# A hand-synchronised two-gate graph-attention layer: layer norm and projections in split float32r, then a tiled adjacency pass with ring buffers over five engines

A Trainium2 kernel in raw Bass, reviewed for correctness before it was run.

## The reference

~~~python
import numpy as np
import jax
import jax.numpy as jnp
def _softmax(x, axis=-1):
    return jax.nn.softmax(x, axis=axis)
def _gelu(x):
    return jax.nn.gelu(x, approximate=True)
def _silu(x):
    return jax.nn.silu(x)
def _sigmoid(x):
    return jax.nn.sigmoid(x)
def _layernorm(x, axis=-1, eps=1e-05):
    m = jnp.mean(x, axis=axis, keepdims=True)
    v = jnp.var(x, axis=axis, keepdims=True)
    return (x - m) / jnp.sqrt(v + eps)
def _scatter_add(tgt, idx, src, axis=0):
    return tgt.at[idx].add(src)
def _segment_sum(src, seg, n):
    return jax.ops.segment_sum(src, seg, n)
kernel_name = 'mk_adj_preln_d1_adj_r2_63244f'
def setup_inputs(seed: int=0):
    np.random.seed(seed)
    _w = jnp.asarray
    def _rec_inputs():
        import jax
        import jax.numpy as jnp
        _gk = jax.random.key(seed)
        x = -0.0005963 + 1.001 * jax.random.normal(jax.random.fold_in(_gk, 1), (4096, 256), jnp.float32)
        _w = (1.0 + jnp.arange(4096, dtype=jnp.float32)) ** (-0.5)
        _w = _w / _w.mean()
        _pij = jnp.clip(0.00195312 * _w[:, None] * _w[None, :], 0.0, 1.0)
        _a = jax.random.uniform(jax.random.fold_in(_gk, 2), (4096, 4096)) < _pij
        _af = _a.astype(jnp.float32)
        adj = _af
        return (x, adj)
    x, adj = _rec_inputs()
    def _L0_gnn_setup():
        import jax, jax.numpy as jnp
        import numpy as np
        N = 3072
        D_IN = 256
        D_OUT = 256
        DENSITY = 0.005
        key = jax.random.key(seed)
        ks = jax.random.split(key, 12)
        x = jax.random.normal(ks[0], (N, D_IN), dtype=jnp.float32)
        adj_a = (jax.random.uniform(ks[1], (N, N)) < DENSITY).astype(jnp.float32)
        adj_b = (jax.random.uniform(ks[2], (N, N)) < DENSITY).astype(jnp.float32)
        W_sa = jax.random.normal(ks[3], (D_IN, D_OUT), dtype=jnp.float32) * (1.414 / np.sqrt(D_IN + D_OUT))
        a_sa = jax.random.normal(ks[4], (1, 2 * D_OUT), dtype=jnp.float32) * (1.414 / np.sqrt(1 + 2 * D_OUT))
        stdv = 1.0 / np.sqrt(D_OUT)
        W_gcnb = jax.random.uniform(ks[5], (D_IN, D_OUT), minval=-stdv, maxval=stdv, dtype=jnp.float32)
        b_gcnb = jax.random.uniform(ks[6], (D_OUT,), minval=-stdv, maxval=stdv, dtype=jnp.float32)
        s = 1.0 / np.sqrt(2 * D_IN)
        Wa = jax.random.uniform(ks[7], (1, 2 * D_IN), minval=-s, maxval=s, dtype=jnp.float32)
        ba = jax.random.uniform(ks[8], (1,), minval=-s, maxval=s, dtype=jnp.float32)
        Wb = jax.random.uniform(ks[9], (1, 2 * D_IN), minval=-s, maxval=s, dtype=jnp.float32)
        bb = jax.random.uniform(ks[10], (1,), minval=-s, maxval=s, dtype=jnp.float32)
        return {'x': x, 'adj_a': adj_a, 'adj_b': adj_b, 'W_sa': W_sa, 'a_sa': a_sa, 'W_gcnb': W_gcnb, 'b_gcnb': b_gcnb, 'Wa': Wa, 'ba': ba, 'Wb': Wb, 'bb': bb}
    _L0_gnn_all = _L0_gnn_setup()
    _L0_gnn_in = {k: v for k, v in _L0_gnn_all.items() if k in ('W_sa', 'a_sa', 'W_gcnb', 'b_gcnb', 'Wa', 'ba', 'Wb', 'bb')}
    del _L0_gnn_all
    return {'x': x, 'adj': adj, 'L0_gnn_W_sa': _L0_gnn_in['W_sa'], 'L0_gnn_a_sa': _L0_gnn_in['a_sa'], 'L0_gnn_W_gcnb': _L0_gnn_in['W_gcnb'], 'L0_gnn_b_gcnb': _L0_gnn_in['b_gcnb'], 'L0_gnn_Wa': _L0_gnn_in['Wa'], 'L0_gnn_ba': _L0_gnn_in['ba'], 'L0_gnn_Wb': _L0_gnn_in['Wb'], 'L0_gnn_bb': _L0_gnn_in['bb']}
def reference(x, adj, L0_gnn_W_sa, L0_gnn_a_sa, L0_gnn_W_gcnb, L0_gnn_b_gcnb, L0_gnn_Wa, L0_gnn_ba, L0_gnn_Wb, L0_gnn_bb):
    import jax
    import jax.numpy as jnp
    def _L0_gnn_ref(x, adj_a, adj_b, W_sa, a_sa, W_gcnb, b_gcnb, Wa, ba, Wb, bb):
        import jax, jax.numpy as jnp
        import numpy as np
        N = 3072
        D_IN = 256
        D_OUT = 256
        DENSITY = 0.005
        type_sum_a = adj_a @ x
        type_sum_b = adj_b @ x
        attn_a = jax.nn.sigmoid(jnp.concatenate([type_sum_a, x], axis=1) @ Wa.T + ba)
        attn_b = jax.nn.sigmoid(jnp.concatenate([type_sum_b, x], axis=1) @ Wb.T + bb)
        h = x @ W_sa
        Hd = h.shape[1]
        s_left = h @ a_sa[0, :Hd]
        s_right = h @ a_sa[0, Hd:]
        scores = s_left[:, None] + s_right[None, :]
        e = jnp.where(adj_a != 0, jnp.exp(-jax.nn.leaky_relu(scores, 0.01)), 0.0)
        attn = e / (jnp.sum(e, axis=1, keepdims=True) + 1e-05)
        x_a = attn @ h
        x_b = adj_b @ (x @ W_gcnb) + b_gcnb
        return jax.nn.sigmoid(attn_a * x_a + attn_b * x_b)
    h = jnp.maximum(_layernorm(x, axis=-1), 0.0)
    x = x + _L0_gnn_ref(h, adj, adj, L0_gnn_W_sa, L0_gnn_a_sa, L0_gnn_W_gcnb, L0_gnn_b_gcnb, L0_gnn_Wa, L0_gnn_ba, L0_gnn_Wb, L0_gnn_bb)
    return x
_drawn_inputs = setup_inputs
def setup_inputs(seed=0):
    import zlib
    import numpy as np
    out = dict(_drawn_inputs(seed))
    spreads = {}
    factors = {'L0_gnn_a_sa': 8.0, 'L0_gnn_b_gcnb': 8.0, 'L0_gnn_Wa': 4.358}
    for name, (base, spread) in spreads.items():
        noise = np.random.default_rng([zlib.crc32(name.encode()), seed]).standard_normal(out[name].shape)
        drawn = base * np.exp(spread * noise) if base else spread * noise
        out[name] = jnp.asarray(drawn.astype(out[name].dtype))
    for name, factor in factors.items():
        out[name] = (out[name] * factor).astype(out[name].dtype)
    return out
~~~

## The kernel

A first version; none has passed the check yet.

The kernel normalises x, transposes it and projects it once through both weight matrices. The score vectors and gate vectors ride along as extra columns, and every operand of the projection is split into float32r high and low parts to keep near-fp32 precision. It then streams the transposed adjacency in 512-row groups and builds exp(-leaky_relu) as min(exp(-0.99·l - r), exp(-0.01·r)) with exp(-0.01·l) factored out. Both aggregations accumulate in eight PSUM banks. Explicit semaphores and four-deep rings keep all engines busy, and each group's epilogue overlaps the next group's first units.

~~~python
from contextlib import ExitStack
import numpy as np
import concourse.bass as bass
from concourse import mybir
F32 = mybir.dt.float32
F32R = mybir.dt.float32r
ALU = mybir.AluOpType
ACT = mybir.ActivationFunctionType
AX_X = mybir.AxisListType.X
P = 128
GB = 4
GW = GB * P
SLOPE = 0.01
LN_EPS = 1e-5
DEN_EPS = 1e-5
Z_MIN = -88.0
RING = 4
def build(nc, x, adjt, w_sa, a_sa, w_gcn, b_gcn, w_a, b_a, w_b, b_b, out):
    N, D = x.shape
    NB = N // P
    NG = N // GW
    KC = D // P
    WC = D + 4
    MC = D + 2
    LEAD = 7
    PLEAD = 12
    assert NB % RING == 0 and NB > 2 * PLEAD - RING and D == 2 * P
    sl_dram = nc.dram_tensor("sl_scratch", [NB, P], F32, kind="Internal").ap()
    with ExitStack() as top:
        def sem(name):
            return top.enter_context(nc.semaphore(name))
        def sbuf(stack, name, shape, dt):
            return stack.enter_context(nc.sbuf_tensor(name, shape, dt))
        def psum(stack, name, shape, dt):
            return stack.enter_context(nc.psum_tensor(name, shape, dt))
        feat_hi = sbuf(top, "feat_hi", [P, NB, 2, WC], F32R)
        feat_lo = sbuf(top, "feat_lo", [P, NB, 2, WC], F32R)
        raw = sbuf(top, "raw", [P, RING, GW], F32)
        mask = sbuf(top, "mask", [P, RING, GW], F32R)
        node = sbuf(top, "node", [P, NB, 4], F32)
        neg_r = sbuf(top, "neg_r", [P, NB], F32)
        cap = sbuf(top, "cap", [P, NB], F32)
        cfac = sbuf(top, "cfac", [P, NB], F32)
        bias_bc = sbuf(top, "bias_bc", [P, D], F32)
        gate_b = sbuf(top, "gate_b", [P, 2], F32)
        pa = ExitStack()
        xin = sbuf(pa, "xin", [P, 4, D], F32)
        xn = sbuf(pa, "xn", [P, 2, D], F32)
        xt_hi = sbuf(pa, "xt_hi", [P, 2, KC, P], F32R)
        xt_lo = sbuf(pa, "xt_lo", [P, 2, KC, P], F32R)
        wraw = sbuf(pa, "wraw", [P, KC, 2, WC], F32)
        w_hi = sbuf(pa, "w_hi", [P, KC, 2, WC], F32R)
        w_lo = sbuf(pa, "w_lo", [P, KC, 2, WC], F32R)
        a_bc = sbuf(pa, "a_bc", [P, 2, D], F32)
        wprod = sbuf(pa, "wprod", [P, KC, 2, D], F32)
        ident = sbuf(pa, "ident", [P, P], F32)
        stats = sbuf(pa, "stats", [P, 4, 6], F32)
        mv = sbuf(pa, "mv", [P, 4, 2], F32)
        half = sbuf(pa, "half", [P, 1], F32)
        veps = sbuf(pa, "veps", [P, 4], F32)
        rstd = sbuf(pa, "rstd", [P, 4], F32)
        mr = sbuf(pa, "mr", [P, 4], F32)
        nmr = sbuf(pa, "nmr", [P, 4], F32)
        lcol = sbuf(pa, "lcol", [P, NB], F32)
        lrow = sbuf(pa, "lrow", [NB, P], F32)
        pt = psum(pa, "pt", [P, 2, 512], F32)
        pf = psum(pa, "pf", [P, 2, 2, 512], F32)
        pl = psum(pa, "pl", [P, 512], F32)
        pa.close()
        lbc = sbuf(top, "lbc", [P, NG, GW], F32)
        e = sbuf(top, "e", [P, RING, GW], F32)
        g_hi = sbuf(top, "g_hi", [P, RING, GW], F32R)
        g_lo = sbuf(top, "g_lo", [P, RING, GW], F32R)
        stage = sbuf(top, "stage", [P, GB, 2, WC], F32)
        xres = sbuf(top, "xres", [P, GB, D], F32)
        z = sbuf(top, "z", [P, GB, 2], F32)
        zc = sbuf(top, "zc", [P, GB, 2], F32)
        ez = sbuf(top, "ez", [P, GB, 2], F32)
        ez1 = sbuf(top, "ez1", [P, GB, 2], F32)
        gate = sbuf(top, "gate", [P, GB, 2], F32)
        dn = sbuf(top, "dn", [P, GB], F32)
        dn1 = sbuf(top, "dn1", [P, GB], F32)
        rdn = sbuf(top, "rdn", [P, GB], F32)
        crdn = sbuf(top, "crdn", [P, GB], F32)
        ca = sbuf(top, "ca", [P, GB], F32)
        acc = psum(top, "acc", [P, GB, 2, 512], F32)
        w_in = sem("w_in")
        x_in = [sem("x_in0"), sem("x_in1")]
        const_done = sem("const_done")
        w_zero = sem("w_zero")
        w_step = sem("w_step")
        w_ready = sem("w_ready")
        stat_done = sem("stat_done")
        mv_done = sem("mv_done")
        pow_step = sem("pow_step")
        xn_done = sem("xn_done")
        xt_done = sem("xt_done")
        xhi_done = sem("xhi_done")
        xlo_done = sem("xlo_done")
        feat_done = sem("feat_done")
        fhi_done = sem("fhi_done")
        flo_done = sem("flo_done")
        node_step = sem("node_step")
        node_fac = sem("node_fac")
        l_turned = sem("l_turned")
        l_stored = sem("l_stored")
        l_in = sem("l_in")
        l_in_rest = sem("l_in_rest")
        adj_in = [sem("adj_in0"), sem("adj_in1")]
        mask_done = sem("mask_done")
        exp_done = sem("exp_done")
        g_done = sem("g_done")
        ghi_done = sem("ghi_done")
        glo_done = sem("glo_done")
        mm_done = sem("mm_done")
        acc_done = sem("acc_done")
        acc_free = sem("acc_free")
        gate_step = sem("gate_step")
        gate_exp = sem("gate_exp")
        ep_step = sem("ep_step")
        tanh_done = sem("tanh_done")
        sig_done = sem("sig_done")
        fin_done = sem("fin_done")
        res_in = sem("res_in")
        out_done = sem("out_done")
        passed = {nc.scalar.engine: sem("act_passed"), nc.vector.engine: sem("dve_passed"), nc.gpsimd.engine: sem("pool_passed")}
        def apart(eng):
            eng.sem_inc(passed[eng.engine], 1)
        block = top.enter_context(nc.Block())
        xb = x.rearrange("(b p) d -> p b d", p=P)
        ob = out.rearrange("(b p) d -> p b d", p=P)
        adj_v = adjt.rearrange("u p i -> p u i")
        @block.sync
        def _(sp):
            for bank, w in ((0, w_sa), (1, w_gcn)):
                sp.dma_start(wraw[:, :, bank, 0:D], w.rearrange("(c p) n -> p c n", p=P)).then_inc(w_in, 16)
            sp.dma_start(a_bc[:, :, :].rearrange("p c n -> p (c n)"), a_sa.to_broadcast((P, 2 * D))).then_inc(w_in, 16)
            def load_x(b, s):
                sp.dma_start(xin[:, s:s + 2, :], xb[:, bass.ds(b, 2), :]).then_inc(x_in[s // 2], 16)
            load_x(0, 0)
            load_x(2, 2)
            with nc.allow_non_contiguous_dma(reason="four columns of 256 floats"):
                for col, w in ((0, w_a), (1, w_b)):
                    wv = w.rearrange("o (h c p) -> p (o h) c", p=P, c=KC)
                    for c in range(KC):
                        sp.dma_start(wraw[:, c, 1, D + col:D + col + 1], wv[:, 0:1, c]).then_inc(w_in, 16)
                        sp.dma_start(wraw[:, c, 0, D + 2 + col:D + 3 + col], wv[:, 1:2, c]).then_inc(w_in, 16)
            sp.dma_start(bias_bc[:, :], b_gcn.rearrange("(o n) -> o n", o=1).to_broadcast((P, D))).then_inc(w_in, 16)
            sp.dma_start(gate_b[:, 0:1], b_a.rearrange("(o n) -> o n", o=1).to_broadcast((P, 1))).then_inc(w_in, 16)
            sp.dma_start(gate_b[:, 1:2], b_b.rearrange("(o n) -> o n", o=1).to_broadcast((P, 1))).then_inc(w_in, 16)
            def load_adj(u, s):
                sp.dma_start(raw[:, s:s + 2, :], adj_v[:, bass.ds(u, 2), :]).then_inc(adj_in[s // 2], 16)
            load_adj(0, 0)
            load_adj(2, 2)
            with sp.Fori(1, NB // 4) as m:
                for s in (0, 2):
                    sp.wait_ge(xn_done, m * 4 + (s - 2))
                    load_x(m * 4 + s, s)
            sp.wait_ge(acc_free, GB)
            sp.dma_start(sl_dram, lrow[:, :]).then_inc(l_stored, 16)
            sp.wait_ge(l_stored, 16)
            l_flat = sl_dram.rearrange("(o b) p -> o (b p)", o=1)
            lbc_f = lbc[:, :, :].rearrange("p g i -> p (g i)")
            sp.dma_start(lbc_f[:, 0:GW], l_flat[:, 0:GW].to_broadcast((P, GW))).then_inc(l_in, 16)
            sp.dma_start(lbc_f[:, GW:N], l_flat[:, GW:N].to_broadcast((P, N - GW))).then_inc(l_in_rest, 16)
            sp.dma_start(xres[:, :, :], xb[:, 0:GB, :]).then_inc(res_in, 16)
            def adj_body(u):
                for s in (0, 2):
                    sp.wait_ge(mask_done, u + (s - 2))
                    load_adj(u + s, s)
            with sp.Fori(1, NB // 4) as m:
                adj_body(m * 4)
            with sp.Fori(0, NG - 1) as g:
                for q in range(PLEAD // 4 + 1):
                    adj_body(g * NB + (NB + 4 * q))
                sp.wait_ge(fin_done, g + 1)
                sp.dma_start(ob[:, bass.ds(g * GB, GB), :], xres[:, :, :]).then_inc(out_done, 16)
                sp.wait_ge(out_done, g * 16 + 16)
                sp.dma_start(xres[:, :, :], xb[:, bass.ds(g * GB + GB, GB), :]).then_inc(res_in, 16)
                with sp.Fori(PLEAD // 4 + 1, NB // 4) as m:
                    adj_body(g * NB + m * 4 + NB)
            sp.wait_ge(fin_done, NG)
            sp.dma_start(ob[:, (NG - 1) * GB:NG * GB, :], xres[:, :, :]).then_inc(out_done, 16)
            sp.wait_ge(out_done, NG * 16)
        @block.gpsimd
        def _(pool):
            pool.memset(ident[:, :], 0.0).then_inc(const_done, 1)
            pool.memset(wraw[:, :, 1, D + 2:WC], 0.0).then_inc(w_zero, 1)
            pool.memset(half[:, :], -0.5).then_inc(const_done, 1)
            pool.wait_ge(const_done, 2)
            pool.affine_select(out=ident[:, :], in_=ident[:, :], compare_op=ALU.not_equal, fill=1.0,
                               base=0, pattern=[[-1, P]], channel_multiplier=1).then_inc(const_done, 1)
            def to_rstd(b, s):
                pool.wait_ge(mv_done, b + 1)
                apart(pool)
                pool.tensor_scalar(veps[:, s:s + 1], mv[:, s, 1:2], LN_EPS, None, ALU.add).then_inc(pow_step, 1)
                pool.wait_ge(pow_step, b * 4 + 1)
                pool.tensor_tensor(rstd[:, s:s + 1], veps[:, s:s + 1], half[:, :], ALU.pow).then_inc(pow_step, 1)
                pool.wait_ge(pow_step, b * 4 + 2)
                pool.tensor_tensor(mr[:, s:s + 1], mv[:, s, 0:1], rstd[:, s:s + 1], ALU.mult).then_inc(pow_step, 1)
                pool.wait_ge(pow_step, b * 4 + 3)
                apart(pool)
                pool.tensor_scalar(nmr[:, s:s + 1], mr[:, s:s + 1], -1.0, None, ALU.mult).then_inc(pow_step, 1)
            for b in range(4):
                to_rstd(b, b)
            with pool.Fori(1, NB // 4) as m:
                for s in range(4):
                    pool.wait_ge(xn_done, m * 4 + (s - 3))
                    to_rstd(m * 4 + s, s)
            def to_mask(n, s, first=False):
                if s % 2 == 0:
                    pool.wait_ge(adj_in[s // 2], n * 4 + (16 - 4 * s))
                if not first:
                    pool.wait_ge(mm_done, n - (RING - 1))
                apart(pool)
                pool.tensor_copy(mask[:, s, :], raw[:, s, :]).then_inc(mask_done, 1)
            for n in range(RING):
                to_mask(n, n, True)
            with pool.Fori(1, PLEAD // 4) as m:
                for s in range(4):
                    to_mask(m * 4 + s, s)
            def finish(g):
                pool.wait_ge(tanh_done, g + 1)
                t = stage[:, :, 0, 0:D]
                apart(pool)
                pool.tensor_scalar(t, t, 0.5, 0.5, ALU.mult, ALU.add).then_inc(sig_done, 1)
                pool.wait_ge(sig_done, g + 1)
                pool.wait_ge(res_in, g * 16 + 16)
                pool.tensor_tensor(xres[:, :, :], t, xres[:, :, :], ALU.add).then_inc(fin_done, 1)
            with pool.Fori(0, NG - 1) as g:
                with pool.Fori(PLEAD // 4, NB // 4 + PLEAD // 4) as m:
                    for s in range(4):
                        to_mask(g * NB + m * 4 + s, s)
                finish(g)
            with pool.Fori(PLEAD // 4, NB // 4) as m:
                for s in range(4):
                    to_mask(m * 4 + ((NG - 1) * NB + s), s)
            finish(NG - 1)
        @block.scalar
        def _(act):
            def norm(b, s):
                act.wait_ge(pow_step, b * 4 + 4)
                if not (isinstance(b, int) and b < 2):
                    act.wait_ge(xt_done, b - 1)
                apart(act)
                act.activation(xn[:, s % 2, :], xin[:, s, :], ACT.Identity, bias=nmr[:, s:s + 1],
                               scale=rstd[:, s:s + 1]).then_inc(xn_done, 1)
            def split_x(b, s):
                act.wait_ge(xt_done, b + 1)
                if not (isinstance(b, int) and b < 2):
                    act.wait_ge(feat_done, b - 1)
                act.activation(xt_hi[:, s % 2, :, :], pt[:, s % 2, 0:D].rearrange("p (c n) -> p c n", c=KC),
                               ACT.Relu).then_inc(xhi_done, 1)
            def split_feat(b, s):
                act.wait_ge(feat_done, b + 1)
                apart(act)
                act.activation(feat_hi[:, bass.ds(b, 1), :, :].rearrange("p b t n -> p (b t) n"),
                               pf[:, s % 2, :, 0:WC], ACT.Copy).then_inc(fhi_done, 1)
            norm(0, 0)
            norm(1, 1)
            split_x(0, 0)
            norm(2, 2)
            split_x(1, 1)
            split_feat(0, 0)
            with act.Fori(0, NB // 4 - 1) as m:
                for c in range(1, 5):
                    norm(m * 4 + (c + 2), (c + 2) % 4)
                    split_x(m * 4 + (c + 1), (c + 1) % 4)
                    split_feat(m * 4 + c, c % 4)
            for b in range(NB - 3, NB):
                if b + 2 < NB:
                    norm(b + 2, (b + 2) % 4)
                if b + 1 < NB:
                    split_x(b + 1, (b + 1) % 4)
                split_feat(b, b % 4)
            act.wait_ge(node_step, 1)
            act.activation(cap[:, :], node[:, :, 1], ACT.Exp, scale=-SLOPE).then_inc(node_fac, 1)
            act.activation(cfac[:, :], node[:, :, 0], ACT.Exp, scale=-SLOPE).then_inc(node_fac, 1)
            act.wait_ge(l_turned, 1)
            act.activation(lrow[:, :], pl[0:NB, 0:P], ACT.Copy).then_inc(acc_free, GB)
            def to_exp(n, g, j, s, first=False):
                if not first:
                    act.wait_ge(glo_done, n - (RING - 1))
                apart(act)
                act.activation(e[:, s, :], lbc[:, bass.ds(g, 1), :].rearrange("p g i -> p (g i)"), ACT.Exp,
                               bias=neg_r[:, bass.ds(j, 1)], scale=-(1.0 - SLOPE)).then_inc(exp_done, 1)
            def to_hi(n, s, first=False):
                act.wait_ge(g_done, n + 1)
                if not first:
                    act.wait_ge(mm_done, n - (RING - 1))
                act.activation(g_hi[:, s, :], e[:, s, :], ACT.Copy).then_inc(ghi_done, 1)
            def unit(g, j, s):
                n = g * NB + j
                to_exp(n, g, j, s, first=isinstance(n, int) and n < RING)
                if isinstance(n, int):
                    if n:
                        to_hi(n - 1, (s - 1) % RING, first=n - 1 < RING)
                else:
                    to_hi(n - 1, (s - 1) % RING)
            def move_sums(g):
                act.wait_ge(fin_done, g)
                for ib in range(GB):
                    if ib < GB - 1:
                        act.wait_ge(acc_done, g * (GB - 1) + (ib + 1))
                    else:
                        act.wait_ge(mm_done, g * NB + NB)
                    act.activation(stage[:, ib, :, 0:MC], acc[:, ib, :, 0:MC], ACT.Copy).then_inc(acc_free, 1)
                act.wait_ge(gate_step, g * 9 + 3)
                act.activation(ez[:, :, :], zc[:, :, :], ACT.Exp, scale=-1.0).then_inc(gate_exp, 1)
            def last_sigmoid(g):
                act.wait_ge(ep_step, g * (3 * GB) + 3 * GB)
                t = stage[:, :, 0, 0:D]
                act.activation(t, t, ACT.Tanh, scale=0.5).then_inc(tanh_done, 1)
            act.wait_ge(l_in, 16)
            act.wait_ge(node_step, 2)
            for j in range(LEAD):
                unit(0, j, j % RING)
            act.wait_ge(l_in_rest, 16)
            with act.Fori(0, NG - 1) as g:
                with act.Fori(0, (NB - 1 - LEAD) // 4) as m:
                    for c in range(4):
                        unit(g, m * 4 + (LEAD + c), (LEAD + c) % RING)
                unit(g, NB - 1, (NB - 1) % RING)
                for j in range(3):
                    unit(g + 1, j, j)
                move_sums(g)
                for j in range(3, LEAD):
                    unit(g + 1, j, j % RING)
                last_sigmoid(g)
            with act.Fori(0, (NB - 1 - LEAD) // 4) as m:
                for c in range(4):
                    unit(NG - 1, m * 4 + (LEAD + c), (LEAD + c) % RING)
            unit(NG - 1, NB - 1, (NB - 1) % RING)
            to_hi(NG * NB - 1, RING - 1)
            move_sums(NG - 1)
            last_sigmoid(NG - 1)
        @block.vector
        def _(dve):
            dve.wait_ge(w_in, 16 * (6 + 4 * KC))
            for i in range(2):
                dve.tensor_tensor(wprod[:, :, i, :], wraw[:, :, 0, 0:D],
                                  a_bc[:, i:i + 1, :].to_broadcast((P, KC, D)), ALU.mult).then_inc(w_step, 1)
            dve.wait_ge(w_step, 2)
            dve.tensor_reduce(out=wraw[:, :, 0, D:D + 2], in_=wprod[:, :, :, :], axis=AX_X, op=ALU.add).then_inc(w_step, 1)
            dve.wait_ge(w_step, 3)
            dve.wait_ge(w_zero, 1)
            dve.tensor_copy(w_hi[:, :, :, :], wraw[:, :, :, :]).then_inc(w_step, 1)
            dve.wait_ge(w_step, 4)
            flat = "p c t n -> p (c t n)"
            dve.tensor_tensor(w_lo[:, :, :, :].rearrange(flat), wraw[:, :, :, :].rearrange(flat),
                              w_hi[:, :, :, :].bitcast(F32).rearrange(flat), ALU.subtract).then_inc(w_ready, 1)
            def stat(b, s):
                if s % 2 == 0:
                    dve.wait_ge(x_in[s // 2], b * 4 + (16 - 4 * s))
                if not (isinstance(b, int) and b < 4):
                    dve.wait_ge(pow_step, b * 4 - 12)
                dve.bn_stats(stats[:, s, :], xin[:, s, :]).then_inc(stat_done, 1)
                dve.wait_ge(stat_done, b + 1)
                apart(dve)
                dve.bn_aggr(mv[:, s, :], stats[:, s, :]).then_inc(mv_done, 1)
            def rest_x(b, s):
                dve.wait_ge(xhi_done, b + 1)
                dve.scalar_tensor_tensor(
                    out=xt_lo[:, s % 2, :, :].rearrange("p c n -> p (c n)"), in0=pt[:, s % 2, 0:D], scalar=0.0,
                    in1=xt_hi[:, s % 2, :, :].bitcast(F32).rearrange("p c n -> p (c n)"),
                    op0=ALU.max, op1=ALU.subtract).then_inc(xlo_done, 1)
            def rest_feat(b, s):
                dve.wait_ge(fhi_done, b + 1)
                dve.tensor_tensor(feat_lo[:, bass.ds(b, 1), :, :].rearrange("p b t n -> p (b t) n"),
                                  pf[:, s % 2, :, 0:WC],
                                  feat_hi[:, bass.ds(b, 1), :, :].bitcast(F32).rearrange("p b t n -> p (b t) n"),
                                  ALU.subtract).then_inc(flo_done, 1)
            for b in range(3):
                stat(b, b)
            rest_x(0, 0)
            stat(3, 3)
            rest_x(1, 1)
            rest_feat(0, 0)
            with dve.Fori(0, NB // 4 - 1) as m:
                for c in range(1, 5):
                    stat(m * 4 + (c + 3), (c + 3) % 4)
                    rest_x(m * 4 + (c + 1), (c + 1) % 4)
                    rest_feat(m * 4 + c, c % 4)
            for b in range(NB - 3, NB):
                if b + 1 < NB:
                    rest_x(b + 1, (b + 1) % 4)
                rest_feat(b, b % 4)
            dve.wait_ge(flo_done, NB)
            dve.tensor_tensor(node[:, :, :], feat_hi[:, :, 0, D:WC].bitcast(F32), feat_lo[:, :, 0, D:WC].bitcast(F32),
                              ALU.add).then_inc(node_step, 1)
            dve.wait_ge(node_step, 1)
            dve.tensor_scalar(neg_r[:, :], node[:, :, 1], -1.0, None, ALU.mult).then_inc(node_step, 1)
            dve.tensor_copy(lcol[:, :], node[:, :, 0]).then_inc(node_step, 1)
            dve.memset(feat_hi[:, :, 0, D:D + 1].bitcast(F32), 1.0).then_inc(node_step, 1)
            dve.memset(feat_hi[:, :, 0, D + 1:D + 2].bitcast(F32), 0.0).then_inc(node_step, 1)
            dve.memset(feat_lo[:, :, 0, D:D + 2].bitcast(F32), 0.0).then_inc(node_step, 1)
            dve.tensor_tensor(node[:, :, 2:4], node[:, :, 2:4],
                              gate_b[:, :].rearrange("p (o c) -> p o c", o=1).to_broadcast((P, NB, 2)), ALU.add).then_inc(node_step, 1)
            def to_g(n, j, s):
                dve.wait_ge(exp_done, n + 1)
                dve.wait_ge(mask_done, n + 1)
                dve.scalar_tensor_tensor(out=e[:, s, :], in0=e[:, s, :], scalar=cap[:, bass.ds(j, 1)],
                                         in1=mask[:, s, :].bitcast(F32), op0=ALU.min, op1=ALU.mult).then_inc(g_done, 1)
            def to_lo(n, s):
                dve.wait_ge(ghi_done, n + 1)
                dve.tensor_tensor(g_lo[:, s, :], e[:, s, :], g_hi[:, s, :].bitcast(F32), ALU.subtract).then_inc(glo_done, 1)
            def unit(g, j, s):
                n = g * NB + j
                to_g(n, j, s)
                if not isinstance(n, int) or n:
                    to_lo(n - 1, (s - 1) % RING)
            def small_steps(g):
                k = g * 9
                dve.wait_ge(acc_free, g * GB + 2 * GB)
                rows = bass.ds(g * GB, GB)
                dve.tensor_tensor(z[:, :, :], stage[:, :, 1, D:D + 2], node[:, rows, 2:4], ALU.add).then_inc(gate_step, 1)
                dve.tensor_tensor(dn[:, :], stage[:, :, 0, D], cfac[:, rows], ALU.mult).then_inc(gate_step, 1)
                dve.wait_ge(gate_step, k + 1)
                dve.tensor_scalar(zc[:, :, :], z[:, :, :], Z_MIN, None, ALU.max).then_inc(gate_step, 1)
                dve.wait_ge(gate_step, k + 2)
                dve.tensor_scalar(dn1[:, :], dn[:, :], DEN_EPS, None, ALU.add).then_inc(gate_step, 1)
                dve.wait_ge(gate_step, k + 4)
                dve.reciprocal(rdn[:, :], dn1[:, :]).then_inc(gate_step, 1)
                dve.wait_ge(gate_step, k + 5)
                dve.tensor_tensor(crdn[:, :], rdn[:, :], cfac[:, rows], ALU.mult).then_inc(gate_step, 1)
                dve.wait_ge(gate_exp, g + 1)
                dve.tensor_scalar(ez1[:, :, :], ez[:, :, :], 1.0, None, ALU.add).then_inc(gate_step, 1)
                dve.wait_ge(gate_step, k + 7)
                dve.reciprocal(gate[:, :, :], ez1[:, :, :]).then_inc(gate_step, 1)
                dve.wait_ge(gate_step, k + 8)
                dve.tensor_tensor(ca[:, :], crdn[:, :], gate[:, :, 0], ALU.mult).then_inc(gate_step, 1)
            def wide_steps(g, ib):
                k = g * (3 * GB) + 3 * ib
                v = stage[:, ib, 1, 0:D]
                dve.tensor_tensor(v, v, bias_bc[:, :], ALU.add).then_inc(ep_step, 1)
                dve.wait_ge(ep_step, k + 1)
                dve.tensor_scalar(v, v, gate[:, ib, 1:2], None, ALU.mult).then_inc(ep_step, 1)
                dve.wait_ge(ep_step, k + 2)
                if ib == 0:
                    dve.wait_ge(gate_step, g * 9 + 9)
                y = stage[:, ib, 0, 0:D]
                dve.scalar_tensor_tensor(out=y, in0=y, scalar=ca[:, ib:ib + 1], in1=v,
                                         op0=ALU.mult, op1=ALU.add).then_inc(ep_step, 1)
            dve.wait_ge(node_fac, 2)
            dve.wait_ge(node_step, 7)
            for j in range(LEAD):
                unit(0, j, j % RING)
            with dve.Fori(0, NG - 1) as g:
                with dve.Fori(0, (NB - 1 - LEAD) // 4) as m:
                    for c in range(4):
                        unit(g, m * 4 + (LEAD + c), (LEAD + c) % RING)
                unit(g, NB - 1, (NB - 1) % RING)
                for j in range(3):
                    unit(g + 1, j, j)
                small_steps(g)
                for j in range(3, LEAD):
                    unit(g + 1, j, j % RING)
                    wide_steps(g, j - 3)
            with dve.Fori(0, (NB - 1 - LEAD) // 4) as m:
                for c in range(4):
                    unit(NG - 1, m * 4 + (LEAD + c), (LEAD + c) % RING)
            unit(NG - 1, NB - 1, (NB - 1) % RING)
            to_lo(NG * NB - 1, RING - 1)
            small_steps(NG - 1)
            for ib in range(GB):
                wide_steps(NG - 1, ib)
        @block.tensor
        def _(pe):
            def turn(b, s):
                pe.wait_ge(xn_done, b + 1)
                if not (isinstance(b, int) and b < 2):
                    pe.wait_ge(xlo_done, b - 1)
                for c in range(KC):
                    mm = pe.transpose(pt[:, s % 2, c * P:(c + 1) * P], xn[:, s % 2, c * P:(c + 1) * P], ident[:, :])
                mm.then_inc(xt_done, 1)
            def features(b, s):
                pe.wait_ge(xlo_done, b + 1)
                if not (isinstance(b, int) and b < 2):
                    pe.wait_ge(flo_done, b - 1)
                for t in range(2):
                    parts = [(xa, wa, c) for c in range(KC) for xa, wa in ((xt_hi, w_hi), (xt_hi, w_lo), (xt_lo, w_hi))]
                    for i, (xa, wa, c) in enumerate(parts):
                        mm = pe.matmul(pf[:, s % 2, t, 0:WC], xa[:, s % 2, c, :], wa[:, c, t, :],
                                       start=(i == 0), stop=(i == len(parts) - 1))
                mm.then_inc(feat_done, 1)
            pe.wait_ge(const_done, 3)
            turn(0, 0)
            pe.wait_ge(w_ready, 1)
            turn(1, 1)
            features(0, 0)
            with pe.Fori(0, NB // 4 - 1) as m:
                for c in range(1, 5):
                    turn(m * 4 + (c + 1), (c + 1) % 4)
                    features(m * 4 + c, c % 4)
            for b in range(NB - 3, NB):
                if b + 1 < NB:
                    turn(b + 1, (b + 1) % 4)
                features(b, b % 4)
            pe.wait_ge(node_step, 3)
            pe.transpose(pl[0:NB, 0:P], lcol[:, :], ident[:, :]).then_inc(l_turned, 1)
            def unit(g, j, s, first=False, last=False):
                n = g * NB + j
                pe.wait_ge(mask_done, n + 1)
                pe.wait_ge(glo_done, n + 1)
                def part(f, t):
                    return f[:, bass.ds(j, 1), t, 0:MC].rearrange("p b n -> p (b n)")
                for ib in range(GB):
                    cols = slice(ib * P, (ib + 1) * P)
                    if first:
                        pe.wait_ge(acc_free, g * GB + (ib + 1))
                    for i, (lhs, f) in enumerate(((mask, feat_hi), (mask, feat_lo))):
                        mm = pe.matmul(acc[:, ib, 1, 0:MC], lhs[:, s, cols], part(f, 1),
                                       start=(first and i == 0), stop=(last and i == 1))
                    for i, (lhs, f) in enumerate(((g_hi, feat_hi), (g_hi, feat_lo), (g_lo, feat_hi))):
                        mm = pe.matmul(acc[:, ib, 0, 0:MC], lhs[:, s, cols], part(f, 0),
                                       start=(first and i == 0), stop=(last and i == 2))
                    if last and ib < GB - 1:
                        mm.then_inc(acc_done, 1)
                mm.then_inc(mm_done, 1)
            pe.wait_ge(node_step, 7)
            with pe.Fori(0, NG) as g:
                unit(g, 0, 0, first=True)
                for j in range(1, 3):
                    unit(g, j, j)
                with pe.Fori(0, (NB - 4) // 4) as m:
                    for c in range(4):
                        unit(g, m * 4 + (c + 3), (c + 3) % RING)
                unit(g, NB - 1, RING - 1, last=True)
_INS = ["x", "adjt", "w_sa", "a_sa", "w_gcn", "b_gcn", "w_a", "b_a", "w_b", "b_b"]
def kernel(x, adj, L0_gnn_W_sa, L0_gnn_a_sa, L0_gnn_W_gcnb, L0_gnn_b_gcnb, L0_gnn_Wa, L0_gnn_ba, L0_gnn_Wb, L0_gnn_bb):
    import concourse.bacc as _bacc
    from concourse.bass_utils import run_bass_kernel_spmd as _run
    n = x.shape[0]
    adjt = np.asarray(adj).reshape(n // GW, GW, n // P, P).transpose(0, 2, 3, 1).reshape(-1, P, GW)
    values = [x, adjt, L0_gnn_W_sa, L0_gnn_a_sa, L0_gnn_W_gcnb, L0_gnn_b_gcnb, L0_gnn_Wa, L0_gnn_ba, L0_gnn_Wb, L0_gnn_bb]
    nc = _bacc.Bacc("TRN2", target_bir_lowering=False, num_devices=1)
    arrays, args = {}, []
    for name, v in zip(_INS, values):
        a = np.ascontiguousarray(v)
        arrays[f"in_{name}"] = a
        args.append(nc.dram_tensor(f"in_{name}", a.shape, mybir.dt.from_np(a.dtype), kind="ExternalInput").ap())
    args.append(nc.dram_tensor("out_0", (n, x.shape[1]), F32, kind="ExternalOutput").ap())
    build(nc, *args)
    r = _run(nc, [arrays], core_ids=[0])
    return r.results[0]["out_0"]
~~~

## The check

The check is the build for the chip, then a run in the instruction-level simulator with its race detector on. The run must end, and the outputs must be finite and agree with the reference within bounds. The ways it can end:

A. it passes
B. a data race: two accesses to the same memory (SBUF, PSUM or DRAM) that nothing orders, a PSUM bank conflict among them
C. a semaphore race: a wait that different increments can meet, or an increment or clear that is not ordered with a wait and can change what the wait sees
D. deadlock or hang: instructions wait on each other for ever, whether the build finds the cycle, the simulator stops, or the run times out
E. NaN or inf turns up in an output or on the way
F. wrong values: finite, but they differ from the reference by more than the check allows
G. a read of memory that was never written or still holds another tile's data, or an access out of bounds
H. the build refuses the kernel: no space, an operand or instruction that the hardware rules do not allow, or a check of the builder such as low-precision accumulation
I. the chip stops the program with an error

## The review, before the run

Sizes: NB=32, NG=8, GB=4, RING=4, WC=260, MC=258.

**Space.** Persistent SBUF plus phase B comes to about 205,100 bytes per partition. That fits in roughly 208 KiB (212,992 bytes), provided `pa.close()` returns the phase A region. Phase A uses 7 PSUM banks and `acc` uses all 8.

**Aliasing across `pa.close()`.**
- `lbc` covers `xin`, `xn`, `xt_*`, `wraw` and part of `w_hi`. Its DMA follows `sp.wait_ge(acc_free, GB)`. That comes from the `lrow` copy, after `l_turned`, after `node_step` 3, after `flo_done` 32. ACT has itself seen `feat_done` 32.
- `e` covers the weights and `a_bc`. The same chain orders it.
- `g_hi` covers `wprod`, `ident`, `lcol`, `lrow` and the statistics. ACT waits for `l_in`, which SP issues only after `l_stored`, so the DMA read of `lrow` is finished. Pool's last use is covered by `pow_step` 128.
- `acc` over `pt`/`pf`/`pl`: PE waits for `node_step` 7 and `acc_free`. Safe.

**Phase A counts.**
- `w_in`: 14 DMAs, and the wait is 16·(6+8)=224.
- `x_in`: b=4 needs 32 and b=2 needs 16. Both match.
- `mv` reuse: `b*4-12` is exactly `to_rstd(b-4)` finished.
- `xn`, `pt`, `xt` and `pf` each wait for block b-2. Odd and even blocks use different banks.
- The loops cover b=1..28 and the tail covers 29..31 on ACT, DVE and PE.

**Phase B rings.**
- `raw`: `u+(s-2)` frees exactly slots s and s+1.
- `mask` and `g_hi` wait for `mm_done` n-3. `e` waits for `glo_done` n-3. `g_lo` is ordered through `ghi_done`.
- DVE's reads of `mask` and `g_hi` precede PE's `glo_done` wait, so `mm_done` covers them.

**Group boundary, the likeliest place for a cycle.**
- `move_sums(g)` needs `mm_done` 32(g+1). That needs `to_lo` of unit 31, issued in DVE unit (g+1,0), and `to_hi`, issued in ACT unit (g+1,0). Both come earlier in program order.
- `last_sigmoid(g)` needs mask (g+1,6), hence `mm_done` 32(g+1)+3. PE gets there once `move_sums` releases the banks.
- Pool makes masks through (g+1,11) before `finish(g)`. ACT and DVE can run on to unit 8 without `fin_done`.
- SP's last load before its `fin_done` wait needs `mask_done` 32(g+1)+12, exactly what Pool has produced. No cycle.

**Accumulation.** Each (ib,t) has its own bank and one `start` per group. The `acc_free` offset of 4 matches the waits `g*GB+(ib+1)` on PE and `g*GB+2*GB` on DVE. `acc_done` gives 3 per group, and the last ib uses `mm_done`.

**Epilogue.** `gate_step` counts 9 per group and `ep_step` 12. Each DVE read-after-write has a wait. `fin_done` protects `stage`, and `res_in`/`out_done` protect `xres`.

**Semaphore races.** Ordinary counters have one incrementing engine. DMA counters are waited on in total or have one transfer in flight. The `passed` semaphores are never waited on.

**Values.**
- The host transpose gives [g, jb, jp, i], matching the stationary slices.
- Factoring the exponential is exact algebra. Scores have a standard deviation near 5.7 per side, so exp stays around e^45 at worst, well inside fp32.
- `zc` is clipped at -88, so exp(88) is finite. Empty rows divide by 1e-5.
- Only low×low products are dropped. Every column read from `pf`, `acc` and `stage` has been written.

**Least trust: the build.**
- All float32r matmul operands come from float32r-typed writes, except three column memsets written through `.bitcast(F32)`, such as `dve.memset(feat_hi[:, :, 0, D:D + 1].bitcast(F32), 1.0)`. The values 1.0 and 0.0 are exact. A verifier that insists on a rounding producer could still object.
- `part()` merges a size-1 dimension of stride 520 with 258 columns, which relies on size-1 handling in rearrange.
- `.then_inc(acc_free, GB)` increments by 4 on a compute instruction, while the Trainium skill's overview page gives 1 as the rule.
- `ALU.pow` on Pool and the register-valued waits also depend on builder support.

No ordering or counting fault was found.

A 0.58, B 0.06, C 0.03, D 0.04, E 0.02, F 0.06, G 0.02, H 0.18, I 0.01.

Forecast: A.

## The result

The version passed the check.

## Why

The pass decides the outcome. No earlier try and no run with a part left out is shown, so the reasons below come from tracing the code, and every altered variant named here is not run.

**Group boundary.** Unit 31 of group g is completed inside the next group's first unit, because `unit` calls `to_hi(n - 1, ...)` on ACT and `to_lo(n - 1, ...)` on DVE. ACT therefore places `move_sums(g)` after `unit(g + 1, j, j)` for j = 0..2, and its `act.wait_ge(mm_done, g * NB + NB)` can be met.
- If `move_sums(g)` stood before unit (g+1,0), ACT would wait for matmuls that need a `to_hi` it had not yet issued.
- If it stood after unit (g+1,4), that unit's `to_hi` would wait for `g_done` 32(g+1)+4. DVE gives that only after `small_steps(g)`, which waits for the `acc_free` increments of `move_sums(g)`.

The last group has no next unit, so `to_hi(NG * NB - 1, RING - 1)` and `to_lo(NG * NB - 1, RING - 1)` are written out.

**Pool against SP.** Pool makes masks through (g+1,11) before `finish(g)`. SP runs `range(PLEAD // 4 + 1)`, four bodies, so units 0..15 of group g+1 are requested before `sp.wait_ge(fin_done, g + 1)`. The last of these loads needs `mask_done` 32(g+1)+12, which Pool reaches before `finish(g)`. With two bodies, Pool would wait for unit 8 while SP waited for `fin_done`.

**Rings.**
- `raw`: a load waits for `u + (s - 2)` masks, which frees exactly its two slots. Each half has its own `adj_in` semaphore with one transfer in flight.
- `mask` and `g_hi`: the writer waits for `mm_done` n-3, so unit n-4 has been consumed.
- `e`: `act.wait_ge(glo_done, n - (RING - 1))`.
- `g_lo`: ordered through `ghi_done`, whose producer already waited for `mm_done`. For `raw` and `mask`, a threshold lower by one would let a writer reach a slot still being read. `g_hi` has a second guard: its writer also waits for `g_done` n+1, which follows `mask_done` n+1 and so `mm_done` n-3.

**Reused memory.** If the space freed by `pa.close()` is handed out in order, `lbc`, `e` and `g_hi` lie over phase A buffers. `lrow` is the delicate one, since a DMA reads it. `sp.wait_ge(l_stored, 16)` precedes the `l_in` load, and ACT waits for `l_in` before phase B. In PSUM, `acc` takes all eight banks. PE starts only after `acc_free`, first raised by the copy out of `pl`.

**Accumulation.** Each (ib, t) pair owns a bank and gets one `start` per group. The PSUM page of the Trainium skill says that such a start clears the written bits of the whole bank over the written quadrants, so a shared bank would have lost partial sums. `acc_free` begins at 4, which matches `g * GB + (ib + 1)` on PE and `g * GB + 2 * GB` on DVE.

**Numbers.** exp(-leaky_relu(l+r)) equals exp(-0.01·l) times min(exp(-0.99·l - r), exp(-0.01·r)). `op0=ALU.min` comes before `op1=ALU.mult`, so `e` is capped before it meets the mask. The row sum uses the column set to 1.0 in `feat_hi`. Without the `feat_lo` memset, the low part of the left score would leak into the denominator.

**Build.** The build took the float32r memsets through `.bitcast(F32)`, the size-1 merge in `part`, `ALU.pow` on Pool, and `.then_inc(acc_free, GB)`.

**Not settled.** The actual addresses are not shown, nor the error margin. The `passed` semaphores are raised by `apart` and never waited on; no run shows whether leaving them out would matter.

## On a chip

The overview page of the Trainium skill gives 1 as the increment of a compute semaphore, so `.then_inc(acc_free, GB)` is accepted here but unproven on a chip. Nothing shown compares the simulator's float32r rounding, Pool `pow` or ACT tables with silicon, and no timing was given.

## The review in hindsight

The forecast was right. The deciding step was the group boundary: the review found that `to_hi` and `to_lo` of unit 31 sit in unit (g+1,0), earlier in program order than `move_sums(g)`. It then followed Pool's masks and SP's loads to the same count, 32(g+1)+12. The aliasing paragraph also did real work, since it named what each phase B buffer covers and the chain that orders it.

Its largest doubt, the build, was reasonable on the text available, and everything it listed was accepted.

One gap is small. The phrase "exactly what Pool has produced. No cycle" shows that the count is met but not what it guards. The hard requirement is that SP loads at least through unit 11 before waiting for `fin_done`; by tracing, three bodies would also satisfy it (not run). The review also left out the other side of the window, that DVE's `small_steps(g)` stands before its unit (g+1,3), so ACT could not have postponed `move_sums(g)` past unit (g+1,4).

## What to carry to other kernels

When a pipelined loop finishes unit n-1 inside unit n, find at each outer boundary which later unit holds the last step, and check that, on the engine that issues that step, every wait that depends on it stands after that point. Then check the upper end too: nothing that the postponed step, or work placed before it on its engine, waits for may itself wait for what that step releases. For memory reused across phases, take every old access, DMA reads included, and follow a chain of waits from it to each new writer of those bytes.
